# A change to a kernel

A Trainium2 kernel in raw Bass. Each change is traced through the code before it is run; then its result is given, and at the end why.

## The inputs

From the reference program:

~~~python
kernel_name = 'mk_audio_tower_d1_tok_audfeat512_r4_9bf9b0'
~~~

The reference program's inputs, by name, type and shape:

~~~text
x: float32 [32, 256, 64]
L0_tok_kernel: float32 [9, 64, 128]
L0_tok_bias: float32 [128]
L0_attn_in_proj_w: float32 [128, 644]
L0_attn_conv_w: float32 [384, 1, 4]
L0_attn_conv_b: float32 [384]
L0_attn_dt_bias: float32 [4]
L0_attn_A_log: float32 [4]
L0_attn_D_skip: float32 [4]
L0_attn_norm_w: float32 [256]
L0_attn_out_proj_w: float32 [256, 128]
L0_ffn_ln_in_g: float32 [128]
L0_ffn_ln_in_b: float32 [128]
L0_ffn_router_w: float32 [128, 16]
L0_ffn_router_b: float32 [16]
L0_ffn_ew1: float32 [16, 128, 512]
L0_ffn_eb1: float32 [16, 512]
L0_ffn_ew2: float32 [16, 512, 128]
L0_ffn_eb2: float32 [16, 128]
L0_ffn_sw1: float32 [128, 256]
L0_ffn_sb1: float32 [256]
L0_ffn_sw2: float32 [256, 128]
L0_ffn_sb2: float32 [128]
L0_ffn_ff_ln_g: float32 [128]
L0_ffn_ff_ln_b: float32 [128]
L0_ffn_ff_w1: float32 [128, 512]
L0_ffn_ff_b1: float32 [512]
L0_ffn_ff_w2: float32 [512, 128]
L0_ffn_ff_b2: float32 [128]
~~~

## The kernel

This version passes the check below. Parts that the changes do not touch are left out, as marked.

~~~python
import concourse.bass as bass
from concourse import mybir
from collections import namedtuple
from contextlib import ExitStack
Unit = namedtuple("Unit", "u n q")
def rounds(eng, first, last, turn, stops):
    at = first
    for r in sorted(stops) + [last]:
        if r > at:
            with eng.Fori(at, r) as i:
                turn(i)
        if r in stops:
# ... lines 13 to 53 left out
def later(eng, counter, value):
    if not isinstance(value, int) or value > 0:
        eng.wait_ge(counter, value)
def audio_tower(nc, x2, tok_kernel, tok_bias, in_proj, conv_w, conv_b, dt_bias, A_log, D_skip, norm_w,
# ... lines 58 to 66 left out
    SEQS, LIN, CIN, TAPS = 32, 256, 64, 9
    L = LIN - TAPS + 1
    F = 128
    CH = L // 2
    UNITS = SEQS // 2
    NCH = 2 * SEQS
    UT = 2 * L
    NH, HD, NS = 4, 64, 64
# ... lines 75 to 77 left out
    E, DH, DSH = 16, 512, 256
# ... lines 79 to 83 left out
    T = SEQS * L
    BLK = 128
    NBLK = (2 * T) // BLK + E - 1
    CAP = (T // BLK + 1) * BLK
# ... lines 88 to 93 left out
    GROUPS = [range(u, u + 2) for u in range(0, UNITS - 2, 2)] + [range(u, u + 1) for u in (UNITS - 2, UNITS - 1)]
# ... lines 95 to 101 left out
    NFIRST = 8 * FIRST_ROUNDS + 3
# ... lines 103 to 108 stand in the diff
            return ctx.enter_context(nc.sbuf_tensor(name, shape, dt))
        def sem(name):
            return ctx.enter_context(nc.semaphore(name))
        ident = sb("ident", [128, 128])
        ones_col = sb("ones_col", [128, 1])
# ... lines 114 to 120 stand in the diff
        tokb = sb("tokb", [CH, F])
# ... lines 122 to 125 left out
        a_log = sb("a_log", [CH, NH])
        a_neg = sb("a_neg", [CH, 4, NH])
        d_col = sb("d_col", [128, 2])
# ... lines 129 to 164 left out
        ve3 = sb("ve3", [CH, 4])
        rs3 = sb("rs3", [CH, 4])
# ... lines 167 to 177 left out
        Hb = h_all[0:CH, :]
        MOE = moe_all[0:CH, :]
        LG = sb("LG", [CH, NCH * E])
        ARENA = 31480
        arena_at = nc.sbuf_base
        arena = sb("arena", [128, ARENA])
        pos = [0]
        def take(parts, *shape):
            n = 1
            for k in shape:
                n *= k
            v = arena[0:parts, pos[0]:pos[0] + n]
            pos[0] += n
            assert pos[0] <= ARENA, pos[0]
            if len(shape) == 2:
                v = v.rearrange("p (a b) -> p a b", b=shape[1])
            if len(shape) == 3:
                v = v.rearrange("p (a b c) -> p a b c", b=shape[1], c=shape[2])
            return v
# ... lines 197 to 209 left out
        def take_pair(name, shape):
# ... lines 211 to 214 left out
            for part in ("hi", "lo"):
                pos[0] += pos[0] % 8 and 8 - pos[0] % 8
                pair.append(nc.alloc_sbuf_tensor_at(f"{name}_{part}", shape, mybir.dt.float32r,
                                                    offset=arena_at + 4 * pos[0]))
                pos[0] += n
# ... lines 220 to 226 stand in the diff
        x_all = early(128, 2 * SEQS, CIN)
# ... lines 228 to 234 left out
        band = early(128, 4, CH)
# ... lines 236 to 239 left out
        iota_i = early(128, E).bitcast(i32)
# ... lines 241 to 253 stand in the diff
        st = take(CH, 4, 6)
# ... lines 255 to 266 left out
        factor = take(CH, 16, NK)
# ... lines 268 to 280 stand in the diff
        v_t = take(CH, 4 * F)
        v_b_at = pos[0]
# ... lines 283 to 307 left out
        pos[0] = tables_at
# ... lines 309 to 325 left out
        pos[0] = routed_at - E * (EW + DH)
# ... lines 327 to 332 left out
        pos[0] = 0
# ... lines 334 to 339 left out
        pos[0] = 0
        GY = [take(CH, 8, F) for _ in range(2)]
# ... lines 342 to 347 left out
        rest2 = take(CH, 4 * F)
        pos[0] = staged_at
        w_f1r = take_pair("w_f1r", [128, DH])
        w_f1s = take(128, DH)
        psum = ctx.enter_context(nc.psum_tensor("psum", [128, 8, 512], fp32))
        chain_count = {}
        def link(eng, counter, ins):
            chain_count[counter.name] = chain_count.get(counter.name, 0) + 1
            ins.then_inc(counter, 1)
            eng.wait_ge(counter, chain_count[counter.name])
        XPARTS = 4
        ld_x = [sem(f"ld_x{n}") for n in range(XPARTS)]
        ld_tok = sem("ld_tok")
        ld_bias = sem("ld_bias")
        ld_proj = sem("ld_proj")
# ... lines 363 to 370 stand in the diff
        row_squares_ready = sem("row_squares_ready")
        windows_ready = sem("windows_ready")
        wsq_ready = sem("wsq_ready")
        ident_ready = sem("ident_ready")
        consts_ready = sem("consts_ready")
        states_ready = sem("states_ready")
        warm = sem("warm")
        scale_ready = sem("scale_ready")
        splits_ready = sem("splits_ready")
        wnorm_ready = sem("wnorm_ready")
# ... lines 381 to 387 stand in the diff
        def parts_at(t):
            return {0: [1], 1: [2, 3]}.get(t, [])
        def rows(v, parts):
# ... lines 391 to 397 stand in the diff
                 "lg_ready up_psum up_used ffn_scaled down_psum moe_ready staged mask_ready ranks_psum "
                 "slots_ready idx_ready seen_ready total_psum tail_ready entry_ready entry_psum "
                 "diff_ready gate_ready late_load first_load tails_filled counted table_ready")
# ... lines 401 to 406 stand in the diff
        def at(t, lag):
# ... lines 408 to 416 left out
        def rows_of(u):
            return slice(4 * F * u, 4 * F * (u + 1))
        XROW, EOFF, FOFF = 0, 256, 512
        names = "xT_psum hT_ready w1_ready up_psum eh_ready down_psum yo_ready"
# ... lines 421 to 428 stand in the diff
        with nc.Block() as block:
            x2t = x2.rearrange("(n p) c -> p n c", p=128)
            @block.sync
            def _(sp):
                def load(u):
                    later(sp, S.xT_psum, u - 1)
                    sp.dma_start(xin[u % 2], x2t[:, 4 * u:4 * u + 4, :]).then_inc(x_in[u % 2], 16)
# ... lines 436 to 467 left out
                sp.wait_ge(zeros_ready, 1)
# ... lines 469 to 476 stand in the diff
                    sp.dma_start(w1v[:, e0:e1, DH + NF:EW], rows(eb2[e0:e1].rearrange("e f -> (e f)"), 128)
                                 .rearrange("p o (e f) -> p (o e) f", f=F)).then_inc(loaded, 16)
                sp.wait_ge(S.ip_ready, 4 * UNITS)
                sp.wait_ge(S.pd_ready, UNITS)
                sp.dma_start(w2.rearrange("p (n d) -> p n d", d=F),
                             ew2.rearrange("e h d -> (e h) d").rearrange("(n p) d -> p n d", p=128))\
                    .then_inc(S.late_load, 16)
                sp.wait_ge(S.yg_ready, 2 * UNITS - 2)
                first_layers(LATE, E, S.late_load)
                sp.wait_ge(S.yg_ready, 2 * UNITS)
                first_layers(LAST_FREE, LATE, S.late_load)
                sp.wait_ge(S.po_used, UNITS)
                first_layers(0, LAST_FREE, S.first_load)
                def rows_in(t):
# ... lines 491 to 493 left out
                def fill(e):
# ... lines 495 to 551 left out
            def _(pe):
# ... lines 553 to 604 left out
                def dt_projection(b, t):
# ... lines 606 to 611 stand in the diff
# ... lines 612 to 614 left out
                def bc_projection(b):
                    later(pe, S.ip_used, 4 * b)
                    product(psum[:, 3, 0:UT], [v[:, 512:640] for v in w_in2],
                            [v[:, :, PADL:] for v in hnT2[b % 2]], True, True).then_inc(S.bc_psum, 1)
                def projection(b, k, d):
# ... lines 620 to 628 left out
                    if k == 3:
                        pe.wait_ge(S.ip_used, 4 * b + 3)
                        if d is not None:
                            pe.wait_ge(S.up_used, 2 * d + 2)
# ... lines 633 to 636 left out
                    else:
                        for w in range(KC):
                            last = product(o, [v[:, w, part * 128:(part + 1) * 128] for v in w_tap2],
                                           [v[:, :, w:w + L] for v in hnT2[b % 2]], w == 0, w == KC - 1)
# ... lines 641 to 647 stand in the diff
                            last = nc.tensor.transpose(psum[0:CH, 5 + col // 512,
                                                            col % 512:col % 512 + 128],
                                                       XT[b % 2][:, k, j * CH:(j + 1) * CH], ident[:, :])
                    last.then_inc(S.px_ready, 1)
                def scores(c, n):
                    w = 2 * c + n
                    if n == 0:
                        later(pe, S.ms_ready, c)
                    else:
                        pe.wait_ge(S.m_ready, w)
                    pe.wait_ge(S.bct_ready, c + 1)
                    t0 = n * L
                    nc.tensor.matmul(psum[0:CH, 4, 0:L], BT[c % 2][:, t0:t0 + CH], CT[c % 2][:, t0:t0 + L],
                                     start=True, stop=True)
# ... lines 662 to 684 stand in the diff
# ... lines 685 to 687 left out
# ... lines 688 to 697 stand in the diff
# ... lines 698 to 704 left out
                    last.then_inc(S.po_ready, 1)
                def row_sums(c):
                    pe.wait_ge(S.sq_summed, c + 1)
# ... lines 708 to 714 stand in the diff
# ... lines 715 to 735 left out
                def shared_up(d, b):
# ... lines 737 to 740 left out
                    for k in range(2):
                        nc.tensor.matmul(psum[:, 2 + k, 0:UT], w_s1[:, k * 128:(k + 1) * 128], hhT,
                                         start=True, stop=True).then_inc(S.up_psum, 1)
                def shared_down(d, a, b):
                    if d == 0:
                        pe.wait_ge(S.ffn_scaled, 1)
                    pe.wait_ge(S.up_used, 2 * d + 2)
                    if a is not None:
                        pe.wait_ge(S.tanh_done, a + 1)
                    elif b is not None:
                        pe.wait_ge(S.dtu_ready, b + 1)
# ... lines 752 to 757 stand in the diff
                                                    SH[:, k, j * CH:(j + 1) * CH], w_s2[:, k, :],
                                                    start=(k == 0), stop=(k == 1))
                    last.then_inc(S.down_psum, 1)
# ... lines 761 to 787 left out
                for t in range(STEPS):
                    a, b, c, d = at(t, 0), at(t, 1), at(t, 2), at(t, 3)
                    m = routed(t)
# ... lines 791 to 797 stand in the diff
                    if a is not None: conv(a, b)
                    if d is not None: hh_transposes(d, a, t)
# ... lines 800 to 812 stand in the diff
# ... lines 813 to 892 left out
            def _(act):
# ... lines 894 to 898 left out
                def convT_copy(a):
                    act.wait_ge(S.convT_psum, a + 1)
                    later(act, S.conv_done, a)
                    nc.scalar.activation(cT, psum[:, 1, 0:UT], ACT.Copy).then_inc(S.cT_ready, 1)
                def tanh(a):
                    act.wait_ge(S.conv_done, a + 1)
                    if a % 4 == 0:
                        act.wait_ge(scale_ready, a // 4 + 1)
                    later(act, S.biased, a)
                    for j in range(4):
                        last = nc.scalar.activation(v_t[:, j * F:(j + 1) * F], psum[0:CH, 1, j * F:(j + 1) * F],
                                                    ACT.Tanh, scale=scale[:, 4 * a + j:4 * a + j + 1])
                    last.then_inc(S.tanh_done, 1)
                def relu(a):
                    act.wait_ge(S.biased, a + 1)
                    nc.scalar.activation(Hb[:, rows_of(a)], v_b, ACT.Relu).then_inc(S.h_ready, 1)
# ... lines 915 to 930 left out
                def hnT_copy(a):
                    act.wait_ge(S.hnT_psum, a + 1)
                    later(act, S.ip_ready, 4 * (a - 1))
                    nc.scalar.activation(hnT2[a % 2][0][:, :, PADL:],
                                         psum[:, 0, 0:UT].rearrange("p (b t) -> p b t", b=2),
                                         ACT.Copy).then_inc(S.hn_hi_ready, 1)
                def silu(b, k):
# ... lines 938 to 943 stand in the diff
# ... lines 944 to 947 left out
                def bc_begin(b):
                    act.wait_ge(S.bc_psum, b + 1)
                    later(act, S.bct_ready, b)
                    nc.scalar.activation(bc_sum.rearrange("p b t -> p (b t)"), psum[:, 3, 0:UT], ACT.Identity,
                                         scale=cw_bc[:, KC - 1:KC], bias=cb[:, 2:3]).then_inc(S.bc_begun, 1)
                def bc_silu(b):
                    act.wait_ge(S.bc_used, b + 1)
                    i = bc_sum.rearrange("p b t -> p (b t)")
                    nc.scalar.activation(BT[b % 2], i[0:64, :], ACT.Silu)
# ... lines 957 to 965 stand in the diff
# ... lines 966 to 969 left out
                def stage(d):
# ... lines 971 to 973 left out
                    nc.scalar.activation(x_st[d % NXS][0:CH, :, :, F].bitcast(i32).rearrange("p j k -> p (j k)"),
# ... lines 975 to 980 stand in the diff
                        act.wait_ge(S.up_psum, 2 * d + k + 1)
                        nc.scalar.activation(SH[:, k, :], psum[:, 2 + k, 0:UT], ACT.Silu,
                                             bias=b_s1[:, k:k + 1]).then_inc(S.up_used, 1)
# ... lines 984 to 998 left out
                for t in range(STEPS):
# ... lines 1000 to 1016 left out
# ... lines 1017 to 1027 stand in the diff
                    if d is not None: shared_silu(d)
# ... lines 1029 to 1033 left out
                def act_up(t):
                    act.wait_ge(X.up_psum, t.u + 1)
# ... lines 1036 to 1059 left out
                def last_silu(u):
                    later(act, D.down_psum, u - 1)
                    for k in range(NF):
                        act.wait_ge(D.up_psum, 4 * u + k + 1)
                        nc.scalar.activation(FH[u % 2][:, k, :], psum[:, 1 + k, 0:UT], ACT.Silu,
                                             bias=b_f1[:, k:k + 1]).then_inc(D.up_used, 1)
                act.wait_ge(D.w_parts, 1)
                nc.scalar.activation(w_f1r[0][:, :], w_f1s, ACT.Copy).then_inc(D.w_parts, 1)
                act.wait_ge(D.bias_parts, 2)
# ... lines 1069 to 1072 left out
            @block.gpsimd
# ... lines 1074 to 1080 stand in the diff
                    for c in range(2):
                        v = band[:, 2 * j + c, :]
# ... lines 1083 to 1089 stand in the diff
                        last = nc.gpsimd.affine_select(out=v, in_=v, compare_op=ALU.is_ge, fill=0.0,
                                                       base=TAPS - 1 - 128 * j + CH * c,
                                                       pattern=[[1, CH]], channel_multiplier=-1)
# ... lines 1093 to 1098 left out
                nc.gpsimd.memset(ones_col[:, :], 1.0)
# ... lines 1100 to 1118 stand in the diff
                def wnorm_of(n):
                    pool.wait_ge(wsq_ready, n + 1)
                    nc.gpsimd.tensor_tensor(wnorm[:, part_of(n)], wsq[:, part_of(n)],
                                            half[0:CH, :].to_broadcast([CH, NCH // XPARTS]), ALU.pow)\
# ... lines 1123 to 1134 stand in the diff
                    pool.wait_ge(S.tanh_done, a + 1)
# ... lines 1136 to 1140 left out
                def exp_of(b):
                    pool.wait_ge(S.nab_ready, b + 1)
                    nc.gpsimd.tensor_tensor(ee, euler[0:CH, :], nab, ALU.pow).then_inc(S.exp_ready, 1)
                def rstd_of(a):
# ... lines 1145 to 1148 left out
                    link(pool, S.pool_link, nc.gpsimd.tensor_tensor(rstd, ve, minus_half[0:CH, 0:4], ALU.pow))
# ... lines 1150 to 1168 stand in the diff
                    pool.wait_ge(S.ms_ready, c + 1)
                    nc.gpsimd.tensor_tensor(rr, ms, minus_half[0:CH, 0:4], ALU.pow).then_inc(S.rr_ready, 1)
# ... lines 1171 to 1181 left out
                def scatter(u, js):
# ... lines 1183 to 1188 left out
                    for j in js:
                        for k in range(2):
                            col = 8 * (u - GROUPS[g][0]) + 2 * j + k
# ... lines 1192 to 1196 left out
                for t in range(STEPS):
                    a, b, c, u, v = at(t, 0), at(t, 1), at(t, 2), at(t, 5), at(t, 6)
# ... lines 1199 to 1207 stand in the diff
                    if c == UNITS - 1: scatter(UNITS - 4, (0, 1))
# ... lines 1209 to 1225 left out
                streamed(pool, rows_out, NBLK, 8, {c: lambda c=c: scatter(UNITS - 1, (c,)) for c in range(4)})
# ... lines 1227 to 1239 stand in the diff
                                            b_f2[:, :].unsqueeze(1).broadcast_to([CH, 4, F]), ALU.add)\
                        .then_inc(D.rest_ready, 1)
# ... lines 1242 to 1245 left out
            def _(dve):
# ... lines 1247 to 1259 left out
                def stats(a):
                    dve.wait_ge(S.h_ready, a + 1)
                    later(dve, S.rstd_ready, a)
                    for j in range(4):
                        last = V.bn_stats(st[:, j, :], Hb[:, 4 * F * a + j * F:4 * F * a + (j + 1) * F])
                    own(last)
                    V.memset(wait_carrier[:, :], 0.0)
                    for j in range(4):
                        last = V.bn_aggr(mv[:, j, :], st[:, j, :])
                    last.then_inc(S.stats_ready, 1)
                def dt_first(b):
                    dve.wait_ge(S.pd_ready, b + 1)
                    ins = V.tensor_tensor(uu.rearrange("p (j h) -> p j h", h=NH),
                                          psum[0:CH, 1, :].rearrange("p (j n) -> p j n", n=128)
                                          [:, :, 124:128],
                                          dtb[:, :].unsqueeze(1).broadcast_to([CH, 4, NH]), ALU.add)
# ... lines 1276 to 1281 stand in the diff
                    dve.wait_ge(S.exp_ready, b + 1)
# ... lines 1283 to 1293 left out
                def bc_taps(b):
# ... lines 1295 to 1302 left out
                    last.then_inc(S.bc_used, 1)
                def x_scale(b):
                    dve.wait_ge(S.px_ready, b + 1)
                    dve.wait_ge(S.dt_ready, b + 1)
                    later(dve, S.y_psum, 2 * b)
                    V.tensor_tensor(Xd.rearrange("p j (h d) -> p (j h) d", d=HD),
# ... lines 1309 to 1349 stand in the diff
                    V.tensor_scalar(ms, psum[0:CH, 4, 480:484], 1.0 / DI, EPS, ALU.mult, ALU.add)\
                        .then_inc(S.ms_ready, 1)
                def residual(c):
                    dve.wait_ge(S.rr_ready, c + 1)
                    dve.wait_ge(S.po_ready, c + 1)
# ... lines 1355 to 1496 left out
                def table(n):
                    first, size = (0, 128) if n == 1 else (NFIRST, NBLK - NFIRST)
                    dve.wait_ge(S.entry_psum, n)
                    V.tensor_copy(TABLE[:, :].rearrange("p (k n) -> p k n", n=256)[:, :, first:first + size],
                                  psum[0:1, 1, 0:384].rearrange("p (k n) -> p k n", n=128)[:, :, 0:size])\
# ... lines 1502 to 1512 stand in the diff
                V.memset(factor[:, :, 0:1], 0.0)
# ... lines 1514 to 1534 left out
                for t in range(STEPS):
                    a, b, c, d = at(t, 0), at(t, 1), at(t, 2), at(t, 3)
                    if t == 3:
                        dve.wait_ge(ld_ffn, 16 * 15)
                        V.tensor_scalar(b_s2[:, :], b_s2[:, :], 0.25, None, ALU.mult)
# ... lines 1540 to 1554 stand in the diff
                    if d is not None: logits(d)
                    if t == COUNT_AT:
                        dve.wait_ge(S.bct_ready, UNITS)
                        count(1)
                    if m is not None: slots(m)
# ... lines 1560 to 1565 stand in the diff
# ... lines 1566 to 1614 left out
                V.tensor_scalar(w_f1s, w_f1[:, :], fg[:, 0:1], None, ALU.mult).then_inc(D.w_parts, 1)
                dve.wait_ge(D.bias_parts, 1)
                V.tensor_tensor(b_f1[:, :], b_f1[:, :], psum[:, 7, 0:NF], ALU.add).then_inc(D.bias_parts, 1)
                dve.wait_ge(D.w_parts, 2)
# ... lines 1619 to 1625 stand in the diff
                    later(dve, D.fh_ready, u - 1)
                    g = mo[u % 2]
                    for j in range(4):
                        ins = V.scalar_tensor_tensor(g[:, j, :], GY[u % 2][:, 2 * j, :],
# ... lines 1630 to 1632 left out
                    for j in range(4):
                        ins = V.scalar_tensor_tensor(g[:, j, :], GY[u % 2][:, 2 * j + 1, :],
# ... lines 1635 to 1639 left out
                    for j in range(4):
                        ins = V.bn_stats(st3[:, j, :], g[:, j, :])
                    last(ins)
                    V.memset(wait_carrier[:, :], 0.0)
                    for j in range(4):
                        ins = V.bn_aggr(mv3[:, j, :], st3[:, j, :])
# ... lines 1646 to 1694 left out
~~~

## The check

Each version is built for the chip and then run in the instruction-level simulator with its race detector on. The run must end, and the outputs must be finite and agree with the reference within bounds. A version can fail by a data race, a semaphore race, a deadlock, NaN or inf, wrong values, a read of memory that it has not written, or a refusal by the build. The simulator fills memory that was never written with NaN and refuses most reads of bytes that still belong to an earlier tile. The race detector takes semaphore waits and drains, with what follows from them, as order. Queue order serves between TensorE's matmuls and transposes, except in the row-tile case below; on another engine it does not order a compute instruction's write after an earlier compute instruction's read, whatever the distance. It also counts as data races, when nothing orders them, two engines on one PSUM bank and 32-partition quadrant, reads included; two matmuls from different row tiles of one tiling mode into one bank and quadrant; and two Pool instructions in which different Q7 cores both read or both write the same 16 partitions, the cores being counted from each operand's start partition. A wait on an engine's compute instruction covers its earlier compute instructions. Most reads of SBUF or PSUM bytes last written under another tensor's name are refused, padding included.

## Change 1, to the kernel above

~~~diff
--- before.py
+++ after.py
@@ -103,6 +103,7 @@
     FILL_ROUND = 2
     x_slots = nc.dram_tensor("x_slots", (SLOTS, F + 1), fp32, kind="Internal").ap()
     y_tokens = nc.dram_tensor("y_tokens", (CH * 2 * NCH, F), fp32, kind="Internal").ap()
+    dec_rows_of = nc.dram_tensor("dec_rows_of", (2, 2, 12, CH), fp32, kind="Internal").ap()
     ctx = ExitStack()
     with ctx:
         def sb(name, shape, dt=fp32):
@@ -114,7 +115,6 @@
         minus_half = sb("minus_half", [128, 8])
         euler = sb("euler", [128, 16])
         eps_row = sb("eps_row", [128, 4])
-        keep = sb("keep", [CH, 4 * NH])
         wait_carrier = sb("wait_carrier", [1, 1])
         warm_in = sb("warm_in", [1, 1])
         warm_out = sb("warm_out", [1, 1])
@@ -220,7 +220,6 @@
                 assert pos[0] <= ARENA, pos[0]
             return pair
         pos[0] = 0
-        diag2 = take(CH, 2, L)
         w_out = take(128, 2, F)
         persist_end = pos[0]
         early = rows_for(moe_all, 0)
@@ -241,13 +240,10 @@
         iota_r = early(128, E).bitcast(i32)
         iota_b = early(128, 1).bitcast(i32)
         pos[0] = persist_end
-        L0 = take(CH, NH, L)
-        L1 = take(CH, NH, CH)
-        M0 = take(CH, NH, L)
-        M1 = take(CH, NH, CH)
-        Tg = take(128, 2, UT)
+        DB = [take(CH, 12, CH) for _ in range(2)]
+        M = take(CH, 3, NH, CH)
         Yg = take(128, 2, UT)
-        Sq = take(128, 2, UT)
+        diag8 = take(CH, 8, CH)
         Xd = take(CH, 4, DI)
         dt = [take(CH, 4 * NH) for _ in range(2)]
         dec = [take(CH, 4, NH) for _ in range(2)]
@@ -268,13 +264,15 @@
         coef = take(CH, 16, NK)
         series = take(CH, 16, NK)
         dA = nab
-        ee2 = take(CH, 16)
+        pos[0] += 16
         free_at_gate = pos[0]
         Z, XT, BT, CT = [None] * 2, [None] * 2, [None] * 2, [None] * 2
+        dec_st = [None] * 2
         for q in (1, 0):
             free_early_at = pos[0]
             Z[q] = take(128, 2, UT)
             XT[q] = take(128, 2, UT)
+            dec_st[q] = arena[64:80, pos[0]:pos[0] + 2 * CH].rearrange("p (k t) -> p k t", t=CH)
             BT[q] = take(64, UT)
             CT[q] = take(64, UT)
         xin = [take(128, 4, 128) for _ in range(2)]
@@ -363,8 +361,6 @@
         ld_ssm = sem("ld_ssm")
         ld_ffn = sem("ld_ffn")
         zeros_ready = sem("zeros_ready")
-        pool_step = sem("pool_step")
-        dve_step = sem("dve_step")
         pool_turns = sem("pool_turns")
         bands_ready = sem("bands_ready")
         squares_ready = sem("squares_ready")
@@ -381,7 +377,6 @@
         folded = sem("folded")
         tokw_padded = sem("tokw_padded")
         hi_ready = sem("hi_ready")
-        a_ready = sem("a_ready")
         splits = [(tokw, [v[:, :, :] for v in tokw2]), (w_in, [v[:, :] for v in w_in2]), (w_tap, [v[:, :, :] for v in w_tap2])]
         def part_of(n):
             return slice(n * NCH // XPARTS, (n + 1) * NCH // XPARTS)
@@ -391,7 +386,7 @@
             return v.rearrange("(a n) -> a n", a=1).partition_broadcast(parts) if len(v.shape) == 1 else v
         names = ("x_in0 x_in1 xT_psum hn_hi_ready xT_ready x_hi_ready convT_psum cT_ready conv_done tanh_done biased h_ready "
                  "stats_ready rstd_ready hn_ready hnT_psum hnT_ready pd_ready dtu_ready ip_ready ip_used "
-                 "bc_psum bc_begun bc_used bct_ready nab_ready exp_ready dt_ready dec_ready px_ready xd_ready g_ready pb_ready scan_done "
+                 "bc_psum bc_begun bc_used bct_ready nab_ready exp_ready dt_ready dec_ready px_ready xd_ready g_ready dect_psum dect_copied cum_ready dec_stored db_here0 db_here1 scan_done "
                  "m_ready y_psum t_ready yg_ready sq_ready sq_summed po_ready pr_ready ms_ready rr_ready "
                  "po_used dve_link pool_link "
                  "spare_filled st_zeroed ve8_ready rs8_ready xst_ready hhT_psum hhT_ready lg_psum "
@@ -401,6 +396,7 @@
         s = {n: sem("a_" + n) for n in names.split()}
         S = namedtuple("S", s)(**s)
         x_in = (S.x_in0, S.x_in1)
+        db_here = (S.db_here0, S.db_here1)
         scattered = [sem(f"scattered{q}") for q in range(NXS)]
         chunks = (("x", 0, 2), ("x", 1, 2), ("z", 0, 3), ("z", 1, 3))
         STEPS = UNITS + 6
@@ -421,8 +417,8 @@
         X = namedtuple("X", names)(*[sem("x_" + n) for n in names.split()])
         x_here = [sem(f"x_here{q}") for q in range(8)]
         y_stored = [sem(f"y_stored{q}") for q in range(8)]
-        names = ("y0 y1 mixed ve_ready pow_done rs_ready fh_ready fhT_psum fh_hi fhT_ready "
-                 "up_psum up_used down_psum rest_ready out_ready st0 st1 dve_own pool_own w_parts bias_parts")
+        names = ("y0 y1 mixed ve_ready rs_ready fh_ready fhT_psum fh_hi fhT_ready "
+                 "up_psum up_used down_psum rest_ready out_ready st0 st1 w_parts bias_parts")
         D = namedtuple("D", names)(*[sem("d_" + n) for n in names.split()])
         y_here = (D.y0, D.y1)
         stored = (D.st0, D.st1)
@@ -469,8 +465,26 @@
                 for n in range(SPARE):
                     sp.dma_start(x_slots[E * CAP + n * BLK:E * CAP + (n + 1) * BLK, :], zero_src[:, :])\
                         .then_inc(S.spare_filled, 16)
-                for u in range(2, UNITS):
-                    load(u)
+                def decays_out(b):
+                    sp.wait_ge(S.cum_ready, b + 1)
+                    for n in range(2):
+                        later(sp, db_here[n], 16 * (b - 1))
+                    for n in range(2):
+                        sp.dma_start(dec_rows_of[b % 2, n, 0:8, :], dec_st[b % 2][8 * n:8 * n + 8, 0, :])\
+                            .then_inc(S.dec_stored, 16)
+                        sp.dma_start(dec_rows_of[b % 2, n, 8:12, :], dec_st[b % 2][8 * n + 4:8 * n + 8, 1, :])\
+                            .then_inc(S.dec_stored, 16)
+                def decays_in(b):
+                    sp.wait_ge(S.dec_stored, 64 * (b + 1))
+                    for n in range(2):
+                        later(sp, S.m_ready, 2 * (b - 1) + n + 1)
+                        sp.dma_start(DB[n].rearrange("p r t -> p (r t)"),
+                                     rows(dec_rows_of[b % 2, n].rearrange("r t -> (r t)"), CH)
+                                     .rearrange("p o t -> p (o t)"))\
+                            .then_inc(db_here[n], 16)
+                for t in range(UNITS + 1):
+                    if t + 2 < UNITS: load(t + 2)
+                    if t >= 1: decays_out(t - 1); decays_in(t - 1)
                 w1v = w1.rearrange("p (e h) -> p e h", e=E)
                 def first_layers(e0, e1, loaded):
                     sp.dma_start(w1v[:, e0:e1, 0:DH], ew1[e0:e1].rearrange("e d h -> d e h")).then_inc(loaded, 16)
@@ -606,6 +620,7 @@
                     pe.wait_ge(S.hnT_ready, b + 1)
                     pe.wait_ge(S.tanh_done, b + 1)
                     later(pe, S.moe_ready, t - 3)
+                    later(pe, S.dect_copied, b)
                     for j in range(4):
                         t0 = PADL + CH * (j % 2)
                         last = product(psum[0:CH, 1, 128 * j:128 * j + 128],
@@ -641,7 +656,7 @@
                     last.then_inc(S.ip_ready, 1)
                 def x_rows(b):
                     pe.wait_ge(S.ip_used, 4 * b + 2)
-                    later(pe, S.scan_done, 2 * b)
+                    later(pe, S.xd_ready, b)
                     for j in range(4):
                         for k in range(2):
                             col = j * DI + k * 128
@@ -662,23 +677,16 @@
                     nc.tensor.matmul(psum[0:CH, 4, L:L + CH], BT[c % 2][:, t0 + CH:t0 + L],
                                      CT[c % 2][:, t0 + CH:t0 + L], start=True, stop=True)\
                         .then_inc(S.g_ready, 1)
-                def decays(c, n):
-                    w = 2 * c + n
-                    if n == 0:
-                        pe.wait_ge(S.xd_ready, c + 1)
-                        pe.wait_ge(S.dec_ready, c + 1)
-                    else:
-                        pe.wait_ge(S.scan_done, w)
-                    for h in range(NH):
-                        for k in range(2):
-                            col = (h % 2) * L + k * CH
-                            last = nc.tensor.transpose(psum[0:CH, 5 + h // 2, col:col + CH],
-                                                       dec[c % 2][:, 2 * n + k, h:h + 1].to_broadcast([CH, CH]),
-                                                       ident[0:CH, 0:CH])
-                    last.then_inc(S.pb_ready, 1)
+                def dec_rows(b, a):
+                    pe.wait_ge(S.dec_ready, b + 1)
+                    if a is not None:
+                        pe.wait_ge(S.tanh_done, a + 1)
+                    nc.tensor.transpose(psum[0:16, 1, 0:CH], dec[b % 2].rearrange("p j h -> p (j h)"),
+                                        ident[0:CH, 0:CH]).then_inc(S.dect_psum, 1)
                 def mix(c, n):
                     w = 2 * c + n
                     pe.wait_ge(S.m_ready, w + 1)
+                    pe.wait_ge(S.xd_ready, c + 1)
                     if w == 0:
                         pe.wait_ge(wsq_ready, XPARTS)
                     if n == 0:
@@ -688,10 +696,10 @@
                     for h in range(NH):
                         p, k = (h % 2) * 64, h // 2
                         o = psum[p:p + 64, 7, k * L:(k + 1) * L]
-                        nc.tensor.matmul(o, Xd[:, 2 * n, h * HD:(h + 1) * HD], M0[:, h, :],
+                        nc.tensor.matmul(o, Xd[:, 2 * n, h * HD:(h + 1) * HD], M[:, 0:2, h, :],
                                          start=True, stop=False)
                         last = nc.tensor.matmul(o[:, CH:L], Xd[:, 2 * n + 1, h * HD:(h + 1) * HD],
-                                                M1[:, h, :], start=False, stop=True)
+                                                M[:, 2, h, :], start=False, stop=True)
                     last.then_inc(S.y_psum, 1)
                 def output(c):
                     pe.wait_ge(S.yg_ready, 2 * c + 2)
@@ -708,7 +716,7 @@
                     pe.wait_ge(S.m_ready, 2 * c + 2)
                     for j in range(4):
                         last = nc.tensor.matmul(psum[0:CH, 4, 480 + j:481 + j],
-                                                Sq[:, 0, j * CH:(j + 1) * CH], ones_col[:, :],
+                                                XT[c % 2][:, 0, j * CH:(j + 1) * CH], ones_col[:, :],
                                                 start=True, stop=True)
                     last.then_inc(S.pr_ready, 1)
                 def hh_transposes(d, a, t):
@@ -752,6 +760,8 @@
                     else:
                         later(pe, S.moe_ready, d)
                         pe.wait_ge(S.table_ready, 1)
+                    if b is not None:
+                        pe.wait_ge(S.dect_copied, b + 1)
                     for j in range(4):
                         for k in range(2):
                             last = nc.tensor.matmul(psum[0:CH, 1, j * F:(j + 1) * F],
@@ -791,7 +801,7 @@
                     if b == 0:
                         pe.wait_ge(splits_ready, 3)
                         pe.wait_ge(consts_ready, 1)
-                    if c is not None: decays(c, 0); scores(c, 0)
+                    if c is not None: scores(c, 0)
                     if b is not None: dt_projection(b, t); bc_projection(b)
                     if a is not None: x_transposes(a)
                     if b is not None: projection(b, 0, d)
@@ -800,13 +810,14 @@
                     if c is not None: mix(c, 0)
                     if a is not None: conv_rows(a)
                     for n in parts_at(t): windows(n)
-                    if c is not None: scores(c, 1); decays(c, 1)
+                    if c is not None: scores(c, 1)
                     if m is not None: ranks(m, d)
                     if t == COUNT_AT:
                         pe.wait_ge(S.hhT_ready, d + 1)
                         pe.wait_ge(S.lg_ready, d)
                         counts(FULL_GROUPS)
                     if d is not None: logits(d)
+                    if b is not None: dec_rows(b, a)
                     if b is not None: projection(b, 1, None); projection(b, 2, None); x_rows(b)
                     if t == COUNT_AT + 1:
                         pe.wait_ge(S.moe_ready, d)
@@ -938,6 +949,7 @@
                     act.wait_ge(S.ip_ready, 4 * b + k + 1)
                     if k == 0:
                         later(act, S.yg_ready, 2 * (b - 1))
+                        later(act, S.pr_ready, b - 1)
                     what, part, bank = chunks[k]
                     i = psum[:, bank, 0:UT]
                     if what == "z":
@@ -957,9 +969,7 @@
                     nc.scalar.activation(CT[b % 2], i[64:128, :], ACT.Silu).then_inc(S.bct_ready, 1)
                 def square(c, n):
                     act.wait_ge(S.yg_ready, 2 * c + n + 1)
-                    if n == 0:
-                        later(act, S.pr_ready, c)
-                    nc.scalar.activation(Sq[:, :, n * L:(n + 1) * L], Yg[:, :, n * L:(n + 1) * L],
+                    nc.scalar.activation(XT[c % 2][:, :, n * L:(n + 1) * L], Yg[:, :, n * L:(n + 1) * L],
                                          ACT.Square).then_inc(S.sq_ready, 1)
                 def hhT_copy(d):
                     if d == 0:
@@ -975,6 +985,12 @@
                                          row_ids[:, 8 * d:8 * d + 8], ACT.Copy)
                     nc.scalar.activation(x_st[d % NXS][0:CH, :, 1, 0:F], x_st[d % NXS][0:CH, :, 0, 0:F],
                                          ACT.Copy).then_inc(S.staged, 1)
+                def dec_copy(b):
+                    act.wait_ge(S.dect_psum, b + 1)
+                    later(act, S.dec_stored, 64 * (b - 1))
+                    nc.scalar.activation(dec_st[b % 2][:, 1, :], psum[0:16, 1, 0:CH], ACT.Copy)
+                    nc.scalar.activation(dec_st[b % 2][:, 0, 1:], psum[0:16, 1, 1:CH], ACT.Copy)\
+                        .then_inc(S.dect_copied, 1)
                 def shared_silu(d):
                     later(act, S.down_psum, d)
                     for k in range(2):
@@ -1017,11 +1033,13 @@
                     if d is not None: normed(d)
                     if b is not None: silu(b, 0)
                     if d is not None: stage(d)
+                    if a is not None: convT_copy(a)
                     if b is not None: bc_silu(b)
-                    if a is not None: convT_copy(a)
                     if d is not None: hhT_copy(d)
-                    if a is not None: tanh(a); relu(a)
+                    if a is not None: tanh(a)
                     for n in parts_at(t): squares(n)
+                    if b is not None: dec_copy(b)
+                    if a is not None: relu(a)
                     if b is not None: silu(b, 1)
                     if c is not None: square(c, 0)
                     if b is not None: silu(b, 2)
@@ -1074,7 +1092,7 @@
             def _(pool):
                 nc.gpsimd.memset(ident[:, :], 0.0)
                 nc.gpsimd.memset(half[:, :], 0.5)
-                link(pool, pool_step, nc.gpsimd.memset(band, 1.0))
+                link(pool, S.pool_link, nc.gpsimd.memset(band, 1.0))
                 nc.gpsimd.affine_select(out=ident[:, :], in_=ident[:, :], compare_op=ALU.not_equal, fill=1.0, base=0,
                                         pattern=[[-1, 128]], channel_multiplier=1).then_inc(ident_ready, 1)
                 for j in range(2):
@@ -1083,7 +1101,7 @@
                         last = nc.gpsimd.affine_select(out=v, in_=v, compare_op=ALU.is_ge, fill=0.0,
                                                        base=128 * j - CH * c, pattern=[[-1, CH]],
                                                        channel_multiplier=1)
-                link(pool, pool_step, last)
+                link(pool, S.pool_link, last)
                 for j in range(2):
                     for c in range(2):
                         v = band[:, 2 * j + c, :]
@@ -1100,19 +1118,18 @@
                 for q in range(3):
                     nc.gpsimd.memset(idx[q][:, :], NO_ROW)
                 nc.gpsimd.memset(ones_sq[:, :], 1.0)
-                nc.gpsimd.memset(diag2, 0.0)
+                nc.gpsimd.memset(diag8, 0.0)
                 nc.gpsimd.memset(tri[:, :], 0.0)
-                link(pool, pool_step, nc.gpsimd.iota(iota_i, pattern=[[-1, E]], base=E, channel_multiplier=0))
+                link(pool, S.pool_link, nc.gpsimd.iota(iota_i, pattern=[[-1, E]], base=E, channel_multiplier=0))
                 nc.gpsimd.tensor_copy(rev_iota[:, :], iota_i)
-                link(pool, pool_step, nc.gpsimd.iota(iota_r, pattern=[[CAP, E]], base=0, channel_multiplier=0))
+                link(pool, S.pool_link, nc.gpsimd.iota(iota_r, pattern=[[CAP, E]], base=0, channel_multiplier=0))
                 nc.gpsimd.tensor_copy(region[:, :], iota_r)
-                link(pool, pool_step, nc.gpsimd.iota(iota_b, pattern=[[128, 1]], base=0,
+                link(pool, S.pool_link, nc.gpsimd.iota(iota_b, pattern=[[128, 1]], base=0,
                                                      channel_multiplier=1))
                 nc.gpsimd.tensor_copy(block_no[:, :], iota_b)
                 nc.gpsimd.iota(row_ids[:, :], pattern=[[1, 2 * NCH]], base=0, channel_multiplier=2 * NCH)
-                nc.gpsimd.affine_select(out=diag2[:, :, 0:CH], in_=diag2[:, :, 0:CH],
-                                        compare_op=ALU.not_equal, fill=1.0, base=0,
-                                        pattern=[[0, 2], [-1, CH]], channel_multiplier=1)
+                nc.gpsimd.affine_select(out=diag8, in_=diag8, compare_op=ALU.not_equal, fill=1.0, base=0,
+                                        pattern=[[0, 8], [-1, CH]], channel_multiplier=1)
                 nc.gpsimd.affine_select(out=tri[:, :], in_=tri[:, :], compare_op=ALU.is_ge, fill=1.0,
                                         base=0, pattern=[[-1, CH]], channel_multiplier=1).then_inc(consts_ready, 1)
                 pool.wait_ge(consts_ready, 1)
@@ -1123,12 +1140,12 @@
                         .then_inc(wnorm_ready, 1)
                 wnorm_of(0)
                 pool.wait_ge(ld_ssm, 16 * 8)
-                link(pool, pool_step, nc.gpsimd.tensor_tensor(a_neg[:, 0, :], euler[0:CH, 0:NH], a_log[:, :],
+                link(pool, S.pool_link, nc.gpsimd.tensor_tensor(a_neg[:, 0, :], euler[0:CH, 0:NH], a_log[:, :],
                                                               ALU.pow))
                 for j in range(3, -1, -1):
                     last = nc.gpsimd.tensor_scalar(a_neg[:, j, :], a_neg[:, 0, :], -1.0, 0.0,
                                                    ALU.mult, ALU.add)
-                link(pool, pool_step, last)
+                link(pool, S.pool_link, last)
                 pool.wait_ge(ld_bias, 16)
                 last_slot = pool.to_reg(SLOTS - 1)
                 def add_bias(a):
@@ -1150,19 +1167,16 @@
                     nc.gpsimd.tensor_tensor(nmn[:, :], neg[:, :], rstd, ALU.mult).then_inc(S.rstd_ready, 1)
                 def decay_of(b):
                     pool.wait_ge(S.dt_ready, b + 1)
-                    later(pool, S.pb_ready, 2 * (b - 1))
+                    later(pool, S.dect_psum, b - 1)
                     link(pool, S.pool_link, nc.gpsimd.tensor_tensor(
                         dA, dt[b % 2], a_neg[:, :, :].rearrange("p j h -> p (j h)"), ALU.mult))
-                    link(pool, S.pool_link, nc.gpsimd.tensor_tensor(ee2, euler[0:CH, :], dA, ALU.pow))
-                    nc.gpsimd.tensor_tensor(dec[b % 2].rearrange("p j h -> p (j h)"), ee2, keep[:, :],
-                                            ALU.mult).then_inc(S.dec_ready, 1)
+                    nc.gpsimd.tensor_tensor(dec[b % 2].rearrange("p j h -> p (j h)"), euler[0:CH, :], dA, ALU.pow)\
+                        .then_inc(S.dec_ready, 1)
                 def gate(c, n):
                     pool.wait_ge(S.t_ready, 2 * c + n + 1)
                     if n == 0:
                         pool.wait_ge(S.ip_used, 4 * c + 4)
-                        later(pool, S.po_ready, c)
-                        later(pool, S.sq_ready, 2 * c)
-                    nc.gpsimd.tensor_tensor(Yg[:, :, n * L:(n + 1) * L], Tg[:, :, n * L:(n + 1) * L],
+                    nc.gpsimd.tensor_tensor(Yg[:, :, n * L:(n + 1) * L], Yg[:, :, n * L:(n + 1) * L],
                                             Z[c % 2][:, :, n * L:(n + 1) * L], ALU.mult)\
                         .then_inc(S.yg_ready, 1)
                 def rr_of(c):
@@ -1199,9 +1213,9 @@
                     early = u is not None and u < UNITS - 5
                     if b is not None: exp_of(b)
                     if v is not None and v < UNITS - 5: scatter(v, (2, 3))
+                    if b is not None: decay_of(b)
                     if a is not None: add_bias(a)
                     if c is not None: gate(c, 0)
-                    if b is not None: decay_of(b)
                     if a is not None: rstd_of(a)
                     for n in parts_at(t): wnorm_of(n)
                     if c is not None: gate(c, 1)
@@ -1227,13 +1241,13 @@
                 def rstd_last(u):
                     pool.wait_ge(D.ve_ready, u + 1)
                     later(pool, D.fh_ready, u)
-                    link(pool, D.pow_done, nc.gpsimd.tensor_tensor(rs3[:, :], ve3[:, :], minus_half[0:CH, 0:4],
+                    link(pool, S.pool_link, nc.gpsimd.tensor_tensor(rs3[:, :], ve3[:, :], minus_half[0:CH, 0:4],
                                                                    ALU.pow))
                     nc.gpsimd.tensor_tensor(nm3[:, :], neg3[:, :], rs3[:, :], ALU.mult).then_inc(D.rs_ready, 1)
                 def rest_of(u):
                     pool.wait_ge(D.mixed, u + 1)
                     later(pool, D.out_ready, u - 3)
-                    link(pool, D.pool_own, nc.gpsimd.tensor_tensor(rest2, Hb[:, rows_of(u)],
+                    link(pool, S.pool_link, nc.gpsimd.tensor_tensor(rest2, Hb[:, rows_of(u)],
                                                                    mo[u % 2].rearrange("p j f -> p (j f)"), ALU.add))
                     nc.gpsimd.tensor_tensor(rest[u % 4].rearrange("p (j f) -> p j f", f=F),
                                             rest2.rearrange("p (j f) -> p j f", f=F),
@@ -1276,6 +1290,7 @@
                     ins.then_inc(S.dtu_ready, 1)
                     dve.wait_ge(S.dtu_ready, b + 1)
                     later(dve, S.exp_ready, b)
+                    later(dve, S.dec_ready, b)
                     V.scalar_tensor_tensor(nab, uu, -1.0, uu, ALU.mult, ALU.min)\
                         .then_inc(S.nab_ready, 1)
                 def dt_rest(b):
@@ -1309,41 +1324,42 @@
                                     psum[0:CH, 5:7, :].rearrange("p k (g d) -> p (k g) d", d=HD),
                                     dt[b % 2].unsqueeze(2).broadcast_to([CH, 4 * NH, HD]),
                                     ALU.mult).then_inc(S.xd_ready, 1)
-                def long_scans(c, n):
-                    dve.wait_ge(S.pb_ready, 2 * c + n + 1)
-                    for g in range(2):
-                        V.tensor_tensor_scan(
-                            L0.rearrange("p h t -> p (h t)")[:, g * 2 * L:(g + 1) * 2 * L],
-                            psum[0:CH, 5 + g, 0:2 * L], diag2.rearrange("p h t -> p (h t)"),
-                            0.0, ALU.mult, ALU.add)
-                def short_scans(c, n):
-                    for h in range(NH):
-                        col = (h % 2) * L + CH
-                        last = V.tensor_tensor_scan(L1[:, h, :], psum[0:CH, 5 + h // 2, col:col + CH],
-                                                    ident[0:CH, 0:CH], 0.0, ALU.mult, ALU.add)
-                    last.then_inc(S.scan_done, 1)
+                def scans(c, n):
+                    dve.wait_ge(db_here[n], 16 * (c + 1))
+                    o = DB[n][:, 0:8, :].rearrange("p r t -> p (r t)")
+                    V.tensor_tensor_scan(o, o, diag8.rearrange("p r t -> p (r t)"), 0.0, ALU.mult, ALU.add)\
+                        .then_inc(S.scan_done, 1)
                 def decayed_scores(c, n):
                     w = 2 * c + n
                     dve.wait_ge(S.scan_done, w + 1)
                     dve.wait_ge(S.g_ready, w + 1)
                     later(dve, S.y_psum, w)
-                    V.tensor_tensor(M0, L0, psum[0:CH, 4, 0:L].unsqueeze(1).broadcast_to([CH, NH, L]),
-                                    ALU.mult)
-                    V.tensor_tensor(M1, L1, psum[0:CH, 4, L:L + CH].unsqueeze(1)
-                                    .broadcast_to([CH, NH, CH]), ALU.mult).then_inc(S.m_ready, 1)
+                    G = psum[0:CH, 4, 0:3 * CH].rearrange("p (k t) -> p k t", t=CH)
+                    V.tensor_tensor(M[:, 0:3:2, :, :], DB[n][:, 0:8, :].rearrange("p (k h) t -> p k h t", h=NH),
+                                    G[:, 0:3:2, :].unsqueeze(2).broadcast_to([CH, 2, NH, CH]), ALU.mult)
+                    for h in range(NH):
+                        last = V.scalar_tensor_tensor(M[:, 1, h, :], G[:, 1, :], DB[n][:, h, CH - 1:CH],
+                                                      DB[n][:, 8 + h, :], ALU.mult, ALU.mult)
+                    last.then_inc(S.m_ready, 1)
+                def cum_decays(b):
+                    dve.wait_ge(S.dect_copied, b + 1)
+                    v = dec_st[b % 2][:, 1, :]
+                    V.tensor_tensor_scan(v, v, ones_col[64:80, :].to_broadcast([16, CH]), 1.0, ALU.mult, ALU.mult)\
+                        .then_inc(S.cum_ready, 1)
                 def skip_add(c, n):
                     w = 2 * c + n
                     dve.wait_ge(S.y_psum, w + 1)
                     if n == 0:
-                        later(dve, S.yg_ready, 2 * c)
+                        later(dve, S.po_ready, c)
+                        later(dve, S.sq_ready, 2 * c)
                     for k in range(2):
                         last = V.scalar_tensor_tensor(
-                            Tg[:, k, n * L:(n + 1) * L], XT[c % 2][:, k, n * L:(n + 1) * L], d_col[:, k:k + 1],
+                            Yg[:, k, n * L:(n + 1) * L], XT[c % 2][:, k, n * L:(n + 1) * L], d_col[:, k:k + 1],
                             psum[:, 7, k * L:(k + 1) * L], ALU.mult, ALU.add)
                     last.then_inc(S.t_ready, 1)
                 def sum_squares(c):
                     dve.wait_ge(S.sq_ready, 2 * c + 2)
-                    V.tensor_tensor(Sq[:, 0, :], Sq[:, 0, :], Sq[:, 1, :], ALU.add)\
+                    V.tensor_tensor(XT[c % 2][:, 0, :], XT[c % 2][:, 0, :], XT[c % 2][:, 1, :], ALU.add)\
                         .then_inc(S.sq_summed, 1)
                 def mean_squares(c):
                     dve.wait_ge(S.pr_ready, c + 1)
@@ -1502,11 +1518,11 @@
                         .then_inc(S.table_ready, 1)
                 V.memset(warm_in[:, :], 0.0).then_inc(warm, 1)
                 V.memset(tokw[64:128, 4, :], 0.0).then_inc(tokw_padded, 1)
-                V.memset(keep[:, :], 1.0)
                 V.memset(seen[:, :], 0.0)
                 V.memset(seen16[:, :], 0.0)
-                link(dve, dve_step, V.memset(wait_carrier[:, :], 0.0))
-                V.memset(keep[0:1, :].rearrange("p (b c h) -> p b c h", b=2, c=2)[:, :, 0, :], 0.0)
+                link(dve, S.dve_link, V.memset(wait_carrier[:, :], 0.0))
+                for q in range(2):
+                    V.memset(dec_st[q][:, 0, 0:1], 0.0)
                 for q in range(2):
                     for part in hnT2[q]:
                         V.memset(part[:, :, 0:PADL].bitcast(fp32), 0.0)
@@ -1540,15 +1556,14 @@
                         V.tensor_scalar(w_s2[:, :, :], w_s2[:, :, :], 0.25, None, ALU.mult)\
                             .then_inc(S.ffn_scaled, 1)
                     m = routed(t)
-                    if c is not None: long_scans(c, 0)
+                    if c is not None: scans(c, 0)
                     if b is not None: dt_first(b)
                     if a: x_rest(a)
-                    if c is not None: short_scans(c, 0); decayed_scores(c, 0)
+                    if c is not None: decayed_scores(c, 0)
                     if t == COUNT_AT + 1: full_blocks()
                     if b is not None: bc_taps(b)
                     if b is not None: dt_rest(b)
-                    if c is not None: skip_add(c, 0); long_scans(c, 1); short_scans(c, 1); decayed_scores(c, 1)
-                    if a is not None: stats(a)
+                    if c is not None: scans(c, 1); skip_add(c, 0); decayed_scores(c, 1)
                     for n in parts_at(t): row_squares(n); window_squares(n)
                     for n in parts_at(t - 1): scale_of(n)
                     if t == 1: dve.wait_ge(consts_ready, 1)
@@ -1560,6 +1575,8 @@
                     if t == COUNT_AT + 1: table(1)
                     for n in chosen(t): choose(n, ("first",))
                     if d == UNITS - 1: choose(len(GROUPS) - 1, ("first", "second")); slots(len(GROUPS) - 1)
+                    if b is not None: cum_decays(b)
+                    if a is not None: stats(a)
                     if c is not None: skip_add(c, 1)
                     if b is not None: x_scale(b)
                     if d is not None: shared_out(d)
@@ -1619,7 +1636,7 @@
                 V.tensor_tensor(w_f1r[1][:, :], w_f1s, w_f1r[0][:, :].bitcast(fp32), ALU.subtract)\
                     .then_inc(D.w_parts, 1)
                 def last(ins):
-                    link(dve, D.dve_own, ins)
+                    link(dve, S.dve_link, ins)
                 def mixture(u):
                     dve.wait_ge(y_here[u % 2], 32 * (u // 2 + 1))
                     later(dve, D.rest_ready, u - 1)
~~~

### Trace

1. The diff, hunk by hunk:
- DRAM `dec_rows_of` (2,2,12,CH) is new.
- `keep`, `diag2`, `L0/L1/M0/M1`, `Tg`, `Sq` and `ee2` go. `DB` (two), `M` and `diag8` come, and `ee2` becomes a 16-word gap.
- `dec_st[q]` is a view on arena partitions 64:80, in the columns of `BT[q]`.
- `pool_step`, `dve_step`, `a_ready`, `pow_done`, `dve_own`, `pool_own` and `pb_ready` go. `dect_psum`, `dect_copied`, `cum_ready`, `dec_stored` and `db_here0/1` come.
- SP: `decays_out` and `decays_in` join the `load` loop.
- PE: `decays` becomes `dec_rows` in bank 1. `mix` uses `M`. `row_sums` reads `XT`. `x_rows` waits `xd_ready`. `dt_projection` and `shared_down` wait `dect_copied`.
- ACT: `square` writes `XT[c % 2]`, `dec_copy` is new, `relu` and `convT_copy` move, and `silu` gains a `pr_ready` wait.
- Pool: `diag8`, `decay_of` without keep, in-place `gate`, and link counters merged.
- DVE: one scan per sequence, new `decayed_scores`, `cum_decays`, `skip_add` into `Yg`, `sum_squares` in `XT`, and `stats` moved.

2. Sizes: L = 248, CH = 124, UT = 496, UNITS = 16. Removed words are 496+992+496+992+496+992+992 = 5456. Added words are 2·1488+1488+992 = 5456. `pos[0] += 16` replaces `ee2`. Thus `free_at_gate` and all later offsets are unchanged, and the arena still fits.

3. Is the arithmetic right? `dec_st[.,0,0]` is zero and the rest of that row is dec; row 1 becomes the product from t=0. The flat scan state·dec+diag8 resets at each row start, because dec there is 0. So row k·4+h holds the product over s<τ≤t. The cross block is L(s,123)·cum(t), which is what `scalar_tensor_tensor` forms from `DB[n][:, h, CH-1:CH]` and `DB[n][:, 8 + h, :]`. Score columns 0:124, 124:248 and 248:372 are G 0, 1 and 2. `M[:, 0:2, h, :]` has 248 columns for `o`. The values agree.

4. Are the operands legal? `cum_decays` has two SBUF inputs, both starting at partition 64, so one quadrant; the Trainium skill's VectorE page warns of a hang only for different start quadrants. The other two-input DVE instructions start at 0, with at most one PSUM input each. `dec_rows` writes 16 partitions of bank 1 by transpose, and `dec_copy` reads them after `dect_psum`. Pool touches no PSUM.

5. Who fills `dec_st`, `DB` and `dec_rows_of`? The zero memset precedes `cum_decays` on DVE, and the DMA waits `cum_ready`, so it is covered. `decays_in(b)` waits `dec_stored` at 64(b+1): b=0 gives 64, b=7 gives 512, b=15 gives 1024. The next four stores are issued only after that wait, so the full count means all landed. Reuse of `dec_rows_of[b%2]` waits `db_here[n]` at 16(b-1), the end of load b-2. `DB[n]` reload waits `m_ready` 2(b-1)+n+1, the last reader of unit b-1. `dec_copy(b)` waits `dec_stored` 64(b-1), covering unit b-2. All close.

6. Can the queues lock? At SP trip t, `load(t+2)` waits `xT_psum` t+1, given early in PE step t, then `decays_out(t-1)` waits for `cum_ready` t, produced in the same step. The next step's `scans(c,0)` then finds its data. On PE `dec_rows` waits `tanh_done` a+1; ACT runs `tanh(a)` before `dec_copy(b)`, and `relu(a)` follows. Pool runs `decay_of(b)` before `add_bias(a)`, and `dt_ready` comes from DVE's `dt_rest`, before `cum_decays`. No cycle shows in the printed lines. Bank 1 passes from tanh to the transpose, then via `dect_copied` to `shared_down`.

7. Is `XT` safe inside the unit loop now that it holds squares? `skip_add(c,n)` reads XT, then `t_ready`, `gate`, `yg_ready`, `square`: ordered. `sum_squares` waits `sq_ready` 2c+2, and `row_sums` waits `sq_summed`. The next writer of the buffer, `silu(b,0)`, waits `pr_ready` b-1, so unit b-2 has been read. That line closes the reuse between units. `Yg` is guarded by `po_ready` c and `sq_ready` 2c.

8. Is `XT` safe against its other tenant? After the unit loop SP loads expert weights into arena space:
- `sp.wait_ge(S.yg_ready, 2 * UNITS - 2)`, then `first_layers(LATE, E, S.late_load)`;
- `sp.wait_ge(S.yg_ready, 2 * UNITS)`, then `first_layers(LAST_FREE, LATE, S.late_load)`;
- `po_used` at UNITS, then `first_layers(0, LAST_FREE, ...)`.
The layout marks match these: `free_at_gate` is taken just before the Z/XT/BT/CT pairs, and `free_early_at` ends as the start of the q=0 pair. Hence q=0 is handed over when unit 14 is gated (value 30), and q=1 when unit 15 is gated (value 32). The definitions of LATE and LAST_FREE and the start of `w1` are left out; the marker names and waits point this way.

9. Before the change XT's last reader was `skip_add`, which precedes `yg_ready`, while `Sq` lay below `free_at_gate` and was reached only by the `po_used` load. Now unit 15 runs: `yg_ready` reaches 32, SP is released, and only then does ACT's `square(15,1)` (`act.wait_ge(S.yg_ready, 2 * c + n + 1)`, 32) write `XT[1]`; DVE adds in `XT[1]`; PE reads it for `row_sums(15)`. Both the DMA and the square follow the same `yg_ready` value, and nothing printed orders one behind the other. The same holds at 30 for `square(14,1)` in `XT[0]`.

10. Could an earlier SP wait cover this? None reaches the full `sq_ready` count, `sq_summed` or `pr_ready` of unit 14 or unit 15. The diff leaves these load waits untouched, so the question does not close.

11. Remaining places: `diag8` and `ones_col` precede `consts_ready`, which DVE awaits at t=1. The merged link counters remain one chain per engine.

12. Weighing: values, space and the DRAM round trip hold. The fault met first is the weight DMA into `XT` columns that still serve the squares of the last two units, unordered on every schedule. If the weights do not overlie XT, the version would pass. The forecast is a data race.

Verdict before the run: it fails with a data race (chance of passing: 22 in 100).

### Result

The version failed with a data race.

~~~text
RaceCondition: Single-core race (core 0)
WRITE(arena) without proper synchronization with prior op WRITE(arena) that updates a_late_load to 32, but this WRITE only waited on a_late_load >= 0. The prior op is SDMA packets on HWDGE queue of SP (qSPDynamicHW) engines 0,1,2,3,4,5,6,7,8,9,10,11,12,13,14,15 (#161 on engine 0).
Prior Instruction I-338 :  SP DMACopy wait:S[a_yg_ready]>=30 out=[dt.float32@arena_set+11826:[[31480, 128], [644, 7], [1, 512]]] in=[dt.float32@in_ew1_set+589824:[[512, 128], [65536, 7], [1, 512]]] queue=qSPDynamicHW mode=Copy oob_is_err=True cce_op=AluOpType.bypass single_packet=False ant_dge_precooked=True  update:S[a_late_load]+=16
Current Instruction I-7480 : ACT Activation wait:S[a_yg_ready]>=30 out=[dt.float32@arena_set+12568:[[31480, 128], [496, 2], [1, 248]]] in=[dt.float32@arena_set+4968:[[31480, 128], [496, 2], [1, 248]], 0, 1, 0] func=ActivationFunctionType.Square  update:S[a_sq_ready]++1
~~~

## Trying a fix

Step 9 found this fault. In the message, I-338 is the `first_layers(LATE, E, S.late_load)` DMA at column 11826, and I-7480 is `square(14, 1)` at 12568, inside `XT[0]`; both carry only `a_yg_ready` >= 30. The wait at 32 has the same gap for `XT[1]`.

~~~diff
--- before.py
+++ after.py
@@ -497,6 +497,8 @@
                     .then_inc(S.late_load, 16)
                 sp.wait_ge(S.yg_ready, 2 * UNITS - 2)
+                sp.wait_ge(S.pr_ready, UNITS - 1)
                 first_layers(LATE, E, S.late_load)
                 sp.wait_ge(S.yg_ready, 2 * UNITS)
+                sp.wait_ge(S.pr_ready, UNITS)
                 first_layers(LAST_FREE, LATE, S.late_load)
                 sp.wait_ge(S.po_used, UNITS)
~~~

`pr_ready` at 15 and 16 follows `row_sums` of units 14 and 15, hence `sq_summed` and `sq_ready`, so each load starts after the last use of its `XT`. SP waits for `po_used` at UNITS soon after, which already lies behind `pr_ready` 16, so a deadlock is unlikely. No space or increment changes. The remaining risk is a second fault in the routed or final phase, much of which is not printed. Chance of passing: 83 in 100.

The patched version passed the check.

The run confirms that the two added waits close the race; it does not test either one alone, and the patched version was not run on a chip. The patch cures the fault and gives up each load's overlap with the squares and row sums that use its `XT`: unit 14's for the first load, unit 15's for the second. The first load may still overlap those of unit 15. The `yg_ready` waits are now implied by the `pr_ready` ones. The forecast's word on `po_used` rests partly on its left-out increment.

## Why change 1 failed

The check's rule decides: two writes to the same bytes that nothing orders race, and waiting for the same count of one semaphore orders neither behind the other. Before the change `skip_add`, ahead of `yg_ready`, was XT's last reader, so those waits were enough. A chip could be harmed too: the Trainium skill's architecture page calls unsynced concurrent access a real hazard, so squares could replace expert weights or the reverse.

The trace in hindsight. Step 9 decided it, naming both pairs, and step 10 rightly found no earlier SP wait that covers them.

Step 8 rested on left-out lines for `LATE`, `LAST_FREE` and the start of `w1`, inferring the overlap from marker names. The message settles the overlap of the first load: the source offset 589824 = 9·65536 makes expert 9 the first one loaded, and the load's words run over `XT[0]`, whose base is 12568 − 248 = 12320. The overlap of the next load with `XT[1]` was not shown by a message, since the run stopped at unit 14; the patched version guards it as well.

To carry over. When a change puts scratch results into a buffer whose space is later reloaded, list every wait that hands that space over and check that the counts waited for by then follow the new last write and read, not just the old last reader.
